# A change to a kernel

A Trainium2 kernel in raw Bass. Each change is traced through the code before it is run; then its result is given, and at the end why.

## The inputs

The reference program's inputs, by name, type and shape:

~~~text
x: float32 [12500, 64]
src: int32 [200000]
dst: int32 [200000]
edge_attr_64: float32 [200000, 64]
edge_weight1: float32 [200000, 1]
L0_gnn_We1: float32 [64, 64]
L0_gnn_be1: float32 [64]
L0_gnn_We2: float32 [64, 64]
L0_gnn_be2: float32 [64]
L0_gnn_Wn1: float32 [128, 128]
L0_gnn_bn1: float32 [128]
L0_gnn_Wn2: float32 [128, 64]
L0_gnn_bn2: float32 [64]
L0_gnn_Ws1: float32 [64, 64]
L0_gnn_bs1: float32 [64]
L0_gnn_Ws2: float32 [64, 64]
L0_gnn_bs2: float32 [64]
~~~

## The kernel

This version passes the check below. Parts that the changes do not touch are left out, as marked.

~~~python
from contextlib import ExitStack
import numpy as np
import concourse.bass as bass
from concourse import mybir
from concourse.alu_op_type import AluOpType as ALU
F32 = mybir.dt.float32
BF16 = mybir.dt.bfloat16
I32 = mybir.dt.int32
U8 = mybir.dt.uint8
ACT = mybir.ActivationFunctionType
AX_X = mybir.AxisListType.X
LN2 = float(np.log(2.0))
P = 128
PAIR = 2 * P
QUAD = 2 * PAIR
W = 64
RING = 4
# ... lines 18 to 24 stand in the diff
def steps(eng, first, last, peel, unroll, body, tail=0):
    start = first + peel
    assert start % unroll == 0
    stop = start + max(0, (last - tail - start) // unroll * unroll)
    for i in range(first, min(start, last)):
        body(i, i % unroll)
    if stop > start:
        with eng.Fori(start, stop - unroll + 1, unroll) as base:
            for u in range(unroll):
                body(base + u, u)
    for i in range(stop, last):
        body(i, i % unroll)
def per_ring(i, u, ring, count):
    if isinstance(i, int):
        return count * (i // ring + 1)
    return (i - u + ring) * (count // ring)
def gnn_layer(nc, x, src, dst, edge_attr, dist, We1, be1, We2, be2, Wn1, bn1, Wn2, bn2,
              Ws1, bs1, Ws2, bs2, out):
    N, D = x.shape
    E = src.shape[0]
    F = 2 * D
    assert D == 64 and F == P and N > P
    PB = 125
    GN = 4 * PB
    NG = N // GN
    NB = 4 * NG
    assert NG * GN == N
    NS = 5
    GS = NG // NS
    assert NS * GS == NG
    SB = -(-N // P)
    SB += SB % 2
    NQ = -(-E // QUAD)
    FULL = E // QUAD
    REM = E - FULL * QUAD
    REMP = REM - PAIR
    assert FULL == NQ - 1 and REMP > 0 and PAIR % REMP == 0 and REMP % 64 == 0
    NT = 4 * NQ
    RG = -(-NQ // P)
    RL = NQ - (RG - 1) * P
    assert RG > 1 and RL > 1
    STEPS = 8
    NODE0 = 206
    BACK = 4
    EARLY = NG - 3
    TAIL0 = NODE0 + STEPS * EARLY
    assert NODE0 % 2 == 0 and EARLY % 2 == 0 and TAIL0 + STEPS < NQ < TAIL0 + STEPS + 3
    def group_at(s):
        return EARLY + (s - TAIL0) // STEPS, (s - TAIL0) % STEPS
    def rows_of(g):
        return P if g < RG - 1 else RL
    with ExitStack() as ctx:
        ctx.enter_context(nc.allow_non_contiguous_dma(reason="small tables"))
        def sb(name, shape, dt=F32):
            return ctx.enter_context(nc.sbuf_tensor(name, shape, dt))
        def sem(name):
            return ctx.enter_context(nc.semaphore(name))
        rel_tab = nc.dram_tensor("rel_tab", (2, RG * P, PAIR), U8, kind="Internal").ap()
        b_tab = nc.dram_tensor("b_tab", (N, F), F32, kind="Internal").ap()
        w_tab = nc.dram_tensor("w_tab", (1, RG * P * 2), I32, kind="Internal").ap()
        ident = sb("ident", [P, P])
# ... lines 86 to 88 left out
        iota_p = sb("iota_p", [P, 1])
# ... lines 90 to 111 left out
        brow1 = sb("brow1", [P, QUAD], BF16)
        brow2 = sb("brow2", [P, QUAD], BF16)
        biasb = sb("biasb", [P, QUAD], BF16)
        rows_i = sb("rows_i", [P, 2, RG, QUAD], I32)
        rows_d = sb("rows_d", [P, RG, QUAD])
        rel_u8 = sb("rel_u8", [P, RG, QUAD], U8)
# ... lines 118 to 122 left out
        w_all = sb("w_all", [1, NQ * 2], I32)
        srcT = sb("srcT", [P, NT], I32)
        relT = sb("relT", [P, NT])
        cutT = sb("cutT", [P, NT])
        spanmax = sb("spanmax", [P, 1])
        flagf = sb("flagf", [1, 2])
        flag_i = sb("flag_i", [1, 2], I32)
        acc = sb("acc", [P, SB * P])
        xs = sb("xs", [P, NB, D])
# ... lines 132 to 141 stand in the diff
        lg = sb("lg", [P, 2, QUAD + PAIR])
        hid = sb("hid", [P, 2, QUAD + PAIR])
        gcut = sb("gcut", [P, 2, PAIR])
        msg = sb("msg", [P, 2, 4, D])
        rows_f = [rows_i[:, 0].bitcast(F32), rows_i[:, 1].bitcast(F32), rows_d]
# ... lines 147 to 153 stand in the diff
        lgn = sb("lgn", [P, 2 * PB])
        reln = sb("reln", [P, 2 * PB])
        hidn = sb("hidn", [P, 2 * PB])
        sq = sb("sq", [P, 4, D])
        svar, veps, lvar, rstd, rsq, rcor = (sb(n, [P, 4]) for n in ("svar", "veps", "lvar", "rstd", "rsq", "rcor"))
        ps = ctx.enter_context(nc.psum_tensor("ps", [P, 8, 512], F32))
        ps_xe, ps_s = ps[:, 4, :], ps[:, 7, :]
# ... lines 161 to 163 left out
        ps_iota = ps_s[:, 3 * P:3 * P + W]
        ps_h = ps[:, 0:2, 3 * P:3 * P + PB]
        ps_y = ps[0:PB, 2:4, 3 * P:4 * P]
        ld_src = [sem(f"ld_src{k}") for k in range(2)]
        ld_x = [sem(f"ld_x{k}") for k in range(NS)]
        ld_dst, ld_dist, ld_wn, ld_w, ld_bd, ld_b = (sem(n) for n in (
            "ld_dst", "ld_dist", "ld_wn", "ld_w", "ld_bd", "ld_b"))
        zeroed, rows_filled, consts, iotas, iota_f, dve_chain = (sem(n) for n in (
            "zeroed", "rows_filled", "consts", "iotas", "iota_f", "dve_chain"))
        src_rows, rel_rows, row_t, row_e = (sem(n) for n in ("src_rows", "rel_rows", "row_t", "row_e"))
        rel_ready, rel_stored, rel_begun, w_ready, w_stored, w_loaded = (sem(n) for n in (
            "rel_ready", "rel_stored", "rel_begun", "w_ready", "w_stored", "w_loaded"))
        span_ready, span_t, flag_ready = sem("span_ready"), sem("span_t"), sem("flag_ready")
# ... lines 177 to 186 stand in the diff
        g_wbc, g_dst, g_idx, g_begun, g_a, g_rel, g_src = (sem(n) for n in (
            "g_wbc", "g_dst", "g_idx", "g_begun", "g_a", "g_rel", "g_src"))
        g_oh, g_mm, g_add = ([sem(f"{n}{k}") for k in range(2)] for n in ("g_oh", "g_mm", "g_add"))
        x_sum, x_two, xc_ready = sem("x_sum"), sem("x_two"), sem("xc_ready")
        h_mm, h_abs, h_relu, h_exp, h_ln, h_b, y_mm, y_add, y_sq, y_sum, y_out, s_out = (sem(n) for n in (
            "h_mm", "h_abs", "h_relu", "h_exp", "h_ln", "h_b", "y_mm", "y_add", "y_sq", "y_sum", "y_out", "s_out"))
        v_eps, v_ln, r_exp, r_sq, r_cor, r_ready = (sem(n) for n in ("v_eps", "v_ln", "r_exp", "r_sq", "r_cor", "r_ready"))
# ... lines 194 to 204 left out
        def _(sp):
            def load_tail(t, to, done):
                sp.dma_start(to[0:RL - 1, RG - 1, :],
                             t[(RG - 1) * P * QUAD:FULL * QUAD].rearrange("(r e) -> r e", e=QUAD)).then_inc(done, 16)
                sp.dma_start(to[RL - 1:RL, RG - 1, 0:PAIR],
                             t[FULL * QUAD:FULL * QUAD + PAIR].rearrange("(r e) -> r e", r=1)).then_inc(done, 16)
                sp.dma_start(to[RL - 1:RL, RG - 1, PAIR:QUAD].rearrange("r (k e) -> r k e", e=REMP),
                             t[FULL * QUAD + PAIR:E].rearrange("(r e) -> r e", r=1).unsqueeze(1).broadcast_to(
                                 [1, PAIR // REMP, REMP])).then_inc(done, 16)
            def head(t, g0, g1):
                return t[g0 * P * QUAD:g1 * P * QUAD].rearrange("(g p e) -> p g e", p=P, e=QUAD)
            ed = dist.rearrange("e a -> (e a)")
            sp.dma_start(rows_i[:, 0, 0:1, :], head(src, 0, 1)).then_inc(ld_src[0], 16)
# ... lines 218 to 245 stand in the diff
            def load_x(n):
                some = slice(GS * n, GS * (n + 1))
                sp.dma_start(xs[0:PB, :, :].rearrange("p (g b) d -> p g (b d)", b=4)[:, some, :],
# ... lines 249 to 255 stand in the diff
            sp.dma_start(rows_i[:, 0, 1:RG - 1, :], head(src, 1, RG - 1)).then_inc(ld_src[1], 16)
            load_tail(src, rows_i[:, 0], ld_src[1])
            for g in range(NG):
                sp.wait_ge(sh_act, g + 1)
                sp.wait_ge(sh_dve, g + 1)
                sp.dma_start(b_tab[g * GN:(g + 1) * GN, :].rearrange("(p b) f -> p (b f)", b=4),
                             share[0:PB, g % SHARES, :, :].rearrange("p b f -> p (b f)")).then_inc(sh_st[g % SHARES], 16)
            for k in range(SHARES):
                sp.wait_ge(sh_st[k], 16 * len(range(k, NG, SHARES)))
# ... lines 265 to 289 stand in the diff
                sp.dma_start(rows, xs[0:PB, bass.ds(g * 4, 4), :].rearrange("p b d -> p (b d)")).then_inc(s_out, 16)
            general = general_of(sp)
# ... lines 292 to 313 stand in the diff
        @block.gpsimd
        def _(pool):
            pool.memset(ident[:, :], 0.0).then_inc(consts, 1)
            pool.wait_ge(consts, 1)
            pool.affine_select(out=ident[:, :], in_=ident[:, :], compare_op=ALU.not_equal, fill=1.0,
                               base=0, pattern=[[-1, P]], channel_multiplier=1).then_inc(consts, 1)
            pool.iota(iota_i[:, :], pattern=[[1, P]], base=0, channel_multiplier=0).then_inc(iotas, 1)
            pool.iota(iota_pi[:, :], pattern=[[1, 1]], base=0, channel_multiplier=1).then_inc(iotas, 1)
            def gather_rows(to, idx, done):
                for t in range(4):
                    pool.indirect_dma_start(to[:, t % 2, t // 2, :], None, x,
                                            bass.IndirectOffsetOnAxis(ap=idx[:, t:t + 1], axis=0)).then_inc(done, 16)
            def fast_step(q):
                if q % P == 0:
                    pool.wait_ge(row_e, 1 if q == 0 else 2 * RG + q // P + 1)
                if q >= ARING:
                    pool.wait_ge(xe_t, q - (ARING - 1))
                gather_rows(ga[:, q % ARING], srcT[:, 4 * q:4 * q + 4], s_ga[q % ARING])
            def general_step(q, u):
                pool.wait_ge(g_idx, q * 32 + 32)
                if reached(q, 1):
                    pool.wait_ge(xe_t, q)
                pool.sem_inc(g_begun, 1)
                gather_rows(ga[:, 0], gen_idx[:, 0:4], g_a)
                gather_rows(ga[:, 1], gen_idx[:, 4:8], g_a)
            for q in range(ARING):
                fast_step(q)
            general = general_of(pool)
            with pool.If(general):
# ... lines 343 to 345 left out
                steps(pool, 0, NQ, RING, RING, general_step, tail=1)
            with pool.Else():
                for q in range(ARING, NQ):
                    fast_step(q)
        @block.tensor
        def _(pe):
            pe.wait_ge(consts, 2)
            def transpose_rows(k, g, n):
# ... lines 354 to 356 left out
                for t in range(4):
                    first = (t // 2) * PAIR + t % 2
                    mm = pe.transpose(ps[:, 6 + n % 2, t * P:t * P + rows],
                                      rows_f[k][0:rows, g, first:first + PAIR - 1:2], ident[0:rows, 0:rows])
                mm.then_inc(row_t, 1)
            def turn(g):
# ... lines 363 to 365 left out
                for h in range(2):
                    mm = pe.transpose(ps_t[g % 2][:, h * PB:(h + 1) * PB],
                                      xs[0:PB, 4 * g + 2 * h:4 * g + 2 * h + 2, :].rearrange("p c d -> p (c d)"),
                                      ident[0:PB, 0:PB])
# ... lines 370 to 384 left out
            pe.transpose(ps[0:1, 5, 0:P], spanmax[:, 0:1], ident[:, :]).then_inc(span_t, 1)
# ... lines 386 to 391 left out
            for g in range(NG):
                if g + 1 < NG:
# ... lines 394 to 405 left out
            pe.wait_ge(shifted, 1)
            pe.matmul(ps[:, 7, 0:D], shift[:, 0, :], wn2[:, :], start=True, stop=True)
            pe.matmul(ps[:, 7, D:2 * D], shift[0:D, 1, :], we2s[:, :], start=True, stop=True)
            pe.matmul(ps[:, 7, 2 * D:3 * D], shift[0:D, 2, :], ws2[0:D, :], start=True, stop=True).then_inc(bias_mm, 1)
            pe.wait_ge(bias_ready, 1)
            pe.wait_ge(ld_bd, 16 * 4)
            pe.wait_ge(sh_act, NG)
# ... lines 413 to 424 stand in the diff
                mm.then_inc(xe_t, 1)
            def gates_in(u, slot):
                for j in range(2):
                    half = slice(j * D, (j + 1) * D)
                    for k in range(2):
                        mm = pe.matmul(ps[k * D:(k + 1) * D, 2 * (u % 2) + j, PAIR:PAIR + P], we1[half, :],
                                       xe[half, slot, 0, k * P:(k + 1) * P], start=True, stop=True)
                return mm
            def front(q, v, node=None):
                u, b = v % RING, v % BRING
                pe.wait_ge(xe_e, q + 1)
# ... lines 436 to 442 stand in the diff
                        weights, rows = (wn1[half, 0, :], xe[half, u % 2, 1, :]) if end == 0 else (bw[half, b, :], ohT[half, u % 2, :])
                        pe.matmul(ps[:, 2 * (u % 2) + k, 0:PAIR], weights, rows,
                                  start=(end == 0), stop=(end == 1), skip_group_check=True)
                if node is not None:
                    node_step(q, *node)
                gates_in(u, u % 2).then_inc(z_mm, 1)
            def mid(q, u, hg, ring):
                pe.wait_ge(hid_b, q + 1)
                if reached(q, ring):
# ... lines 452 to 457 left out
                for j in range(2):
                    mm = pe.matmul(gates[:, :, j, :], hid[:, u % 2, QUAD + j * P:QUAD + (j + 1) * P],
# ... lines 460 to 462 left out
            def back(q, u):
                pe.wait_ge(oh_b, q + 1 if isinstance(q, int) and q == NQ - 1 else q + 2)
                pe.wait_ge(msg_b, q + 1)
                if reached(q, 1):
                    pe.wait_ge(flushed, q)
                for j in range(2):
                    for k in range(2):
                        mm = pe.matmul(ps_s[k * D:(k + 1) * D, 0:W], msg[:, u % 2, 2 * k + j, :],
                                       oh[:, u, 2 * k + j, :], start=(j == 0), stop=(j == 1))
                mm.then_inc(sc_mm, 1)
            def node_hidden(g):
                sums = acc[:, bass.ds(g * GN, GN)].rearrange("f (p b) -> f b p", b=4)
# ... lines 475 to 479 left out
            def node_out(g):
                pe.wait_ge(h_b, g + 1)
                if reached(g, 1):
# ... lines 483 to 493 left out
            def fast_step(s, v, node=None):
                known = isinstance(s, int)
                u = v % RING
                if known and s == 0:
                    transposes(0, 0)
                if not known or s < NQ:
                    front(s, v, node)
                if not known or s + 1 < NQ:
                    transposes(s + 1, (v + 1) % ARING)
                if not known or s >= 3:
# ... lines 504 to 516 stand in the diff
                                          ga[:, end, j, :, :].rearrange("p k d -> p (k d)"), ident[:, :])
                mm.then_inc(xe_t, 1)
                pe.wait_ge(xe_e, q + 1)
                if reached(q, 2):
                    pe.wait_ge(hid_b, q - 1)
                for end in range(2):
                    for k in range(2):
                        half = slice(k * D, (k + 1) * D)
                        pe.matmul(ps[:, 2 * (u % 2) + k, 0:PAIR], wn1[half, end, :], xe[half, end, 1, :],
                                  start=(end == 0), stop=(end == 1), skip_group_check=True)
                gates_in(u, 0).then_inc(z_mm, 1)
                mid(q, u, ps_hg[0], 1)
                with pe.Fori(0, SB // 2) as b:
                    for k in range(2):
                        pe.wait_ge(msg_b, q + 1)
                        pe.wait_ge(g_oh[k], q * (SB // 2) + b + 1)
                        pe.wait_ge(g_add[1 - k], q * (SB // 2) + b + 1)
                        for t in range(4):
                            mm = pe.matmul(ps_s[0:D, 0:P], msg[:, u % 2, t, :], gen_oh[:, k, t, :],
                                           start=(t == 0), stop=(t == 3))
# ... lines 537 to 543 stand in the diff
                    node_out(g)
            with pe.Else():
                steps(pe, 0, NODE0, ARING, ARING, fast_step)
                with pe.Fori(0, EARLY - 1, 2) as g:
                    for u in range(2 * STEPS):
                        fast_step(g * STEPS + (NODE0 + u), (NODE0 + u) % ARING, (g + u // STEPS, u % STEPS))
                for s in range(TAIL0, NQ + 3):
                    fast_step(s, s % ARING, group_at(s))
                node_out(NG - 2)
                pe.wait_ge(flushed, NQ)
                node_hidden(NG - 1)
                node_out(NG - 1)
        @block.scalar
        def _(act):
# ... lines 558 to 585 left out
            for h, v in enumerate((bn2, be2)):
                act.dma_start(brow[:, h, :], row(v).broadcast_to([P, D])).then_inc(ld_b, 16)
            act.dma_start(bs2r[:, :], row(bs2).broadcast_to([P, D])).then_inc(ld_b, 16)
            act.wait_ge(iotas, 2)
            act.copy(iota_n[:, :], iota_i[:, :]).then_inc(iota_f, 1)
            for h in range(2):
                ins = act.activation(iota_p[h * W:(h + 1) * W, :], iota_pi[h * W:(h + 1) * W, :], ACT.Copy, bias=float(-W * h))
# ... lines 593 to 596 left out
            for k in range(2):
                act.dma_start(rel_tab[k].rearrange("(g p) e -> p g e", p=P),
# ... lines 599 to 603 left out
            act.dma_start(w_all[:, :], w_tab[:, 0:NQ * 2]).then_inc(w_loaded, 16)
            for g in range(NG):
                act.wait_ge(sh_mm, g + 1)
                if g >= SHARES:
                    act.wait_ge(sh_st[g % SHARES], 16 * (g // SHARES))
                act.copy(share[0:PB, g % SHARES, 0:4:2, :],
# ... lines 610 to 621 left out
            def evacuate(q, u):
                act.wait_ge(xe_t, q + 1)
                if reached(q, 2):
                    act.wait_ge(z_mm, q - 1)
                act.copy(xe[:, u % 2, :, :].rearrange("p h e -> p (h e)"), ps_xe[:, :]).then_inc(xe_e, 1)
            def sizes(q, u):
                act.wait_ge(z_mm, q + 1)
                if reached(q, 2):
                    act.wait_ge(hid_b, q - 1)
                z = ps[:, 2 * (u % 2):2 * (u % 2) + 2, :]
                act.activation(lg[:, u % 2, 0:QUAD].rearrange("p (k e) -> p k e", k=2), z[:, :, 0:PAIR],
                               ACT.Abs, bias=bn1c[:, 0:1]).then_inc(n_abs, 1)
                act.activation(lg[:, u % 2, QUAD:QUAD + PAIR].rearrange("p (j e) -> p j e", j=2), z[:, :, PAIR:PAIR + P],
                               ACT.Abs, bias=be1c[:, 0:1]).then_inc(e_abs, 1)
            def logs(q, u):
                ln_n, ln_e = lg[:, u % 2, 0:QUAD], lg[:, u % 2, QUAD:QUAD + PAIR]
# ... lines 638 to 645 left out
            def fast_step(q, u, node=None):
                if isinstance(q, int) and q == 0:
                    evacuate(0, 0)
                sizes(q, u)
                if node is not None and node[1] == 0:
                    node_sizes(node[0])
                if not isinstance(q, int) or q + 1 < NQ:
                    evacuate(q + 1, (u + 1) % RING)
                logs(q, u)
                if node is not None:
                    node_step(*node)
            def general_step(q, u):
                act.wait_ge(xe_t, q + 1)
                act.copy(xe[:, 0, :, :].rearrange("p h e -> p (h e)"), ps_xe[:, :])
                act.copy(xe[:, 1, 1, :], ps[:, 5, PAIR:2 * PAIR]).then_inc(xe_e, 1)
                sizes(q, u)
                logs(q, u)
# ... lines 663 to 671 left out
            def node_square(g):
                act.wait_ge(y_add, g + 1)
                act.activation(sq[0:PB, :, :], xs[0:PB, bass.ds(g * 4, 4), :], ACT.Square).then_inc(y_sq, 1)
# ... lines 675 to 687 left out
            with act.If(general):
                steps(act, 0, NQ, RING, RING, general_step, tail=1)
                with act.Fori(0, NG) as g:
# ... lines 691 to 694 left out
            with act.Else():
                steps(act, 0, NODE0, RING, RING, fast_step)
                with act.Fori(0, EARLY) as g:
                    for u in range(STEPS):
                        fast_step(g * STEPS + (NODE0 + u), (NODE0 + u) % RING, (g, u))
                for q in range(TAIL0, NQ):
                    fast_step(q, q % RING, group_at(q))
                node_square(NG - 2)
                node_sizes(NG - 1)
                node_log(NG - 1)
                node_root(NG - 2)
                node_square(NG - 1)
                node_root(NG - 1)
        @block.vector
        def _(dve):
# ... lines 710 to 728 left out
            for g in range(RG):
                past = P * g - (NODE0 - BACK)
                ins = dve.tensor_scalar(lim[:, g:g + 1], quad_f[:, :], GN / STEPS,
                                        GN / STEPS * past + GN + W - 1.0, ALU.mult, ALU.add)
            link(ins)
            link(dve.tensor_scalar(lim[:, :], lim[:, :], GN * (NG - 1) + W - 1.0, None, ALU.min))
# ... lines 735 to 739 left out
            link(dve.tensor_scalar(dmin[:, :, :], dmin[:, :, :], float(N - W), None, ALU.min))
            dve.tensor_copy(w_i[:, :, :], dmin[:, :, :]).then_inc(w_ready, 1)
            dve.tensor_tensor(dmax[:, :, 0, :], dmax[:, :, 0, :], dmin[:, :, :], ALU.subtract)
            link(dve.tensor_tensor(dmax[:, :, 1, :], lim[:, :].unsqueeze(2).broadcast_to([P, RG, 2]), dmin[:, :, :],
# ... lines 744 to 746 left out
            dve.tensor_tensor(drows, drows, dmin[:, :, :].unsqueeze(3).broadcast_to([P, RG, 2, PAIR]),
# ... lines 748 to 755 left out
            dve.tensor_scalar(flag_i[0:1, 0:1], flagf[0:1, 0:1], W - 0.5, None, ALU.is_gt).then_inc(flag_ready, 1)
# ... lines 757 to 765 left out
            for g in range(NG):
                if g + 1 < NG:
                    turned(g + 1)
                dve.wait_ge(sh_mm, g + 1)
                if g >= SHARES:
                    dve.wait_ge(sh_st[g % SHARES], 16 * (g // SHARES))
                dve.tensor_copy(share[0:PB, g % SHARES, 1:4:2, :],
# ... lines 773 to 784 left out
            link(dve.tensor_copy(ps_iota, iota_n[:, 0:W]))
            link(dve.tensor_copy(bsum[:, :, :, :], brow[:, :, :].unsqueeze(2).broadcast_to([P, 2, 4, D])))
# ... lines 787 to 800 left out
                half = slice(h * D, (h + 1) * D)
                dve.tensor_copy(ws1d[:, h, h, :], ws1[:, :])
                link(dve.tensor_scalar(ws2d[half, h, :], ws2[half, :], ws2m[half, 0:1], None, ALU.subtract))
            dve.wait_ge(iota_f, 2)
            dve.wait_ge(row_e, XCOLS)
            for p0, p1 in ((REMP // 2, 64), (64, P)):
                if p0 < p1:
# ... lines 808 to 818 stand in the diff
                    dve.wait_ge(sc_mm, q - 1)
                dve.tensor_tensor(oh[:, u, :, :], ps_iota.unsqueeze(1).broadcast_to([P, 4, W]),
                                  relT[:, quad_cols(q)].unsqueeze(2).broadcast_to([P, 4, W]), ALU.is_equal).then_inc(oh_b, 1)
            def hidden(q, u):
                dve.wait_ge(z_ln, q + 1)
                if reached(q, 2):
                    dve.wait_ge(hg_mm, q - 1)
                dve.scalar_tensor_tensor(
                    out=hid[:, u % 2, 0:QUAD].rearrange("p (k e) -> p k e", k=2),
                    in0=ps[:, 2 * (u % 2):2 * (u % 2) + 2, 0:PAIR], scalar=neg_b[:, 0:1],
                    in1=lg[:, u % 2, 0:QUAD].rearrange("p (k e) -> p k e", k=2), op0=ALU.max, op1=ALU.add)
                dve.scalar_tensor_tensor(
                    out=hid[:, u % 2, QUAD:QUAD + PAIR].rearrange("p (j e) -> p j e", j=2),
                    in0=ps[:, 2 * (u % 2):2 * (u % 2) + 2, PAIR:PAIR + P], scalar=neg_b[:, 1:2],
                    in1=lg[:, u % 2, QUAD:QUAD + PAIR].rearrange("p (j e) -> p j e", j=2), op0=ALU.max, op1=ALU.add).then_inc(hid_b, 1)
            def message(q, u, hg, scattered=sc_mm):
                dve.wait_ge(hg_mm, q + 1)
                dve.tensor_tensor(gcut[:, u % 2, :].rearrange("p (t d) -> p t d", d=D),
                                  hg[:, PAIR:2 * PAIR].rearrange("p (t d) -> p t d", d=D),
                                  cutT[:, quad_cols(q)].unsqueeze(2).broadcast_to([P, 4, D]),
                                  ALU.mult).then_inc(gc_b, 1)
                dve.wait_ge(gc_b, q + 1)
                if scattered is not None:
                    if reached(q, 2):
# ... lines 843 to 846 left out
            def flush(q, u):
                if isinstance(q, int):
                    firsts[:] = [dve.value_load(w_all[0:1, q * 2 + k:q * 2 + k + 1], min_val=0, max_val=N - W)
                                 for k in range(2)]
                else:
                    _, firsts[:] = nc.values_load_multi_w_load_instructions(
                        w_all[0:1, bass.ds(q * 2, 2)], engines=(mybir.EngineType.DVE,), min_val=0, max_val=N - W,
                        skip_runtime_bounds_check_because=IN_RANGE)
                dve.wait_ge(sc_mm, q + 1)
                if reached(q, 1):
                    dve.wait_ge(flushed, q)
                for k in range(2):
                    half = slice(k * D, (k + 1) * D)
# ... lines 860 to 867 stand in the diff
                if node is not None and node[1] == 4:
                    dve.wait_ge(z_ln, s)
                    node_add(node[0])
                if not known or 1 <= s <= NQ:
                    hidden(s - 1, (u - 1) % RING)
                if not known or 2 <= s <= NQ + 1:
                    message(s - 2, (u - 2) % RING, ps_hg[(u - 2) % 2])
# ... lines 875 to 881 stand in the diff
                    flush(s - 3, (u - 3) % RING)
            ACC3 = -(-SB * P // 3)
            def center(k):
                dve.tensor_reduce(xmean[0:PB, bass.ds(k * 4, 4)], xs[0:PB, bass.ds(k * 4, 4), :], AX_X,
                                  ALU.add).then_inc(x_sum, 1)
                dve.wait_ge(x_sum, k + 1)
                dve.scalar_tensor_tensor(out=xs[0:PB, bass.ds(k * 4, 4), :], in0=xs[0:PB, bass.ds(k * 4, 4), :],
                                         scalar=2.0, in1=bs2r[0:PB, :].unsqueeze(1).broadcast_to([PB, 4, D]),
                                         op0=ALU.mult, op1=ALU.add).then_inc(x_two, 1)
                dve.wait_ge(x_two, k + 1)
                dve.scalar_tensor_tensor(
                    out=xs[0:PB, bass.ds(k * 4, 4), :],
                    in0=xmean[0:PB, bass.ds(k * 4, 4)].unsqueeze(2).broadcast_to([PB, 4, D]),
                    scalar=-2.0 / D, in1=xs[0:PB, bass.ds(k * 4, 4), :], op0=ALU.mult, op1=ALU.add).then_inc(xc_ready, 1)
            def general_step(q, u):
                hidden(q, u)
                message(q, u, ps_hg[0], None)
                link2 = q * (SB // 2)
                dve.tensor_copy(gen_rel[:, 0, :], dstT[:, quad_cols(q)]).then_inc(g_rel, 1)
                with dve.Fori(0, SB // 2) as b:
                    for k in range(2):
                        done = q * SB + b * 2 + k + 1 + q
                        dve.wait_ge(g_rel, done)
                        dve.tensor_tensor(gen_oh[:, k, :, :], iota_n[:, :].unsqueeze(1).broadcast_to([P, 4, P]),
                                          gen_rel[:, k, :].unsqueeze(2).broadcast_to([P, 4, P]),
                                          ALU.is_equal).then_inc(g_oh[k], 1)
                        dve.tensor_scalar(gen_rel[:, 1 - k, :], gen_rel[:, k, :], float(P), None,
                                          ALU.subtract).then_inc(g_rel, 1)
                        dve.wait_ge(g_mm[k], link2 + b + 1)
                        dve.wait_ge(g_add[1 - k], link2 + b + 1)
                        cols = bass.ds((b * 2 + k) * P, P)
                        dve.tensor_tensor(acc[0:D, cols], acc[0:D, cols], ps_s[0:D, 0:P],
                                          ALU.add).then_inc(g_add[k], 1)
                dve.memset(flagf[0:1, 1:2], 0.0).then_inc(flushed, 1)
# ... lines 916 to 919 left out
            def node_add(g):
                dve.wait_ge(y_mm, g + 1)
                dve.wait_ge(xc_ready, g + 1)
                rows = xs[0:PB, bass.ds(g * 4, 4), :].rearrange("p (h c) d -> p c h d", c=2)
# ... lines 924 to 929 left out
            def node_scale(g):
# ... lines 931 to 939 left out
                rows = xs[0:PB, bass.ds(g * 4, 4), :]
                dve.tensor_tensor(rows, rows, a.unsqueeze(2).broadcast_to([PB, 4, D]), ALU.mult).then_inc(y_out, 1)
            def node_step(g, off):
                if off == 2:
                    node_hidden(g)
                if off == 6:
                    node_sum(g)
                if off == 7:
                    node_scale(g)
            dve.wait_ge(w_loaded, 16)
            general = general_of(dve)
# ... lines 951 to 956 stand in the diff
                    dve.tensor_tensor(dstT.rearrange("p (q k j) -> p q k j", k=2, j=2)[:, :, k],
                                      relT[:, :].rearrange("p (q k j) -> p q k j", k=2, j=2)[:, :, k],
                                      w_bc.rearrange("p (q c) -> p q c", c=2)[:, :, k:k + 1].broadcast_to([P, NQ, 2]),
                                      ALU.add).then_inc(g_dst, 1)
                dve.wait_ge(g_dst, 2)
                dve.tensor_copy(dst_i, dstT).then_inc(g_dst, 1)
                dve.memset(flagf[0:1, 1:2], 0.0).then_inc(g_add[1], 1)
                steps(dve, 0, NQ, RING, RING, general_step, tail=1)
                for k in range(NG):
                    center(k)
                with dve.Fori(0, NG) as g:
                    node_hidden(g)
                    node_add(g)
                    node_sum(g)
                    node_scale(g)
            with dve.Else():
                for s in range(RING):
                    if s == 3:
                        dve.wait_ge(acc_zeroed, 3)
# ... lines 976 to 991 stand in the diff
                node_scale(NG - 2)
                node_add(NG - 1)
                node_sum(NG - 1)
                node_scale(NG - 1)
_INS = ["x", "src", "dst", "edge_attr_64", "edge_weight1"] + [
    "L0_gnn_" + n for n in ("We1", "be1", "We2", "be2", "Wn1", "bn1", "Wn2", "bn2", "Ws1", "bs1", "Ws2", "bs2")]
def kernel(**inputs):
# ... lines 999 to 1013 left out
~~~

## The check

Each version is built for the chip and then run in the instruction-level simulator with its race detector on. The run must end, and the outputs must be finite and agree with the reference within bounds. A version can fail by a data race, a semaphore race, a deadlock, NaN or inf, wrong values, a read of memory that it has not written, or a refusal by the build. The simulator fills memory that was never written with NaN and refuses most reads of bytes that still belong to an earlier tile. The race detector takes semaphore waits and drains, with what follows from them, as order. Queue order serves between TensorE's matmuls and transposes, except in the row-tile case below; on another engine it does not order a compute instruction's write after an earlier compute instruction's read, whatever the distance. It also counts as data races, when nothing orders them, two engines on one PSUM bank and 32-partition quadrant, reads included; two matmuls from different row tiles of one tiling mode into one bank and quadrant; and two Pool instructions in which different Q7 cores both read or both write the same 16 partitions, the cores being counted from each operand's start partition. A wait on an engine's compute instruction covers its earlier compute instructions. Most reads of SBUF or PSUM bytes last written under another tensor's name are refused, padding included.

## Change 1, to the kernel above

~~~diff
--- before.py
+++ after.py
@@ -18,7 +18,8 @@
 ARING = 16
 EPS = 1e-5
 SHARES = 4
-BRING = 8
+LOAD = 4
+BRING = 2 * LOAD
 IN_RANGE = "windows' places are the least of N - W and of destinations, which are nodes"
 def reached(i, n):
     return not isinstance(i, int) or i >= n
@@ -132,10 +133,10 @@
         xmean = sb("xmean", [P, NB])
         xT = sb("xT", [P, 2, 2, PB])
         share = sb("share", [P, SHARES, 4, F])
-        ea = sb("ea", [P, RING, 2, P])
+        ea = sb("ea", [P, BRING, 2, P])
         ga = sb("ga", [P, ARING, 2, 2, D])
         bw = sb("bw", [P, BRING, F])
-        relb = sb("relb", [P, RING, PAIR], U8)
+        relb = sb("relb", [P, BRING, PAIR], U8)
         ohT = sb("ohT", [P, 2, PAIR])
         oh = sb("oh", [P, RING, 4, W])
         xe = sb("xe", [P, 2, 2, PAIR])
@@ -147,7 +148,7 @@
         w_bc = rows_i[:, 0].rearrange("p g e -> p (g e)")[:, 0:NQ * 2]
         dstT = rows_i[:, 1].rearrange("p g e -> p (g e)")[:, 0:NT].bitcast(F32)
         dst_i = rows_d[:, :, :].rearrange("p g e -> p (g e)")[:, 0:NT].bitcast(I32)
-        gen_flat = sb("gen_flat", [P, 10 * P])
+        gen_flat = share[:, :, :, :].rearrange("p s b f -> p (s b f)")
         gen_oh = gen_flat[:, 0:8 * P].rearrange("p (k t w) -> p k t w", k=2, w=P)
         gen_idx = gen_flat[:, 8 * P:8 * P + 8].bitcast(I32)
         gen_rel = gen_flat[:, 9 * P:9 * P + 8].rearrange("p (k t) -> p k t", k=2)
@@ -177,10 +178,10 @@
         acc_zeroed, shifted, bias_mm, bias_ready = (sem(n) for n in ("acc_zeroed", "shifted", "bias_mm", "bias_ready"))
         t_mm, t_e, sh_mm, sh_act, sh_dve = (sem(n) for n in ("t_mm", "t_e", "sh_mm", "sh_act", "sh_dve"))
         sh_st = [sem(f"sh_st{k}") for k in range(SHARES)]
-        s_ea = {k: sem(f"s_ea{k}") for k in range(0, RING, 2)}
+        s_ea = {k: sem(f"s_ea{k}") for k in range(0, BRING, LOAD)}
         s_ga = [sem(f"s_ga{k}") for k in range(ARING)]
-        s_bw = {k: sem(f"s_bw{k}") for k in range(0, BRING, 2)}
-        s_rel = {k: sem(f"s_rel{k}") for k in range(0, RING, 2)}
+        s_bw = {k: sem(f"s_bw{k}") for k in range(0, BRING, LOAD)}
+        s_rel = {k: sem(f"s_rel{k}") for k in range(0, BRING, LOAD)}
         xe_t, xe_e, oht_b, oh_b, z_mm, n_abs, e_abs, n_exp, e_exp, z_ln, hid_b, hg_mm, gc_b, msg_b, sc_mm, flushed = (
             sem(n) for n in ("xe_t", "xe_e", "oht_b", "oh_b", "z_mm", "n_abs", "e_abs", "n_exp", "e_exp", "z_ln", "hid_b",
                              "hg_mm", "gc_b", "msg_b", "sc_mm", "flushed"))
@@ -218,28 +219,29 @@
             sp.dma_start(rows_i[:, 1, 0:RG - 1, :], head(dst, 0, RG - 1)).then_inc(ld_dst, 16)
             sp.wait_ge(rows_filled, 1)
             load_tail(dst, rows_i[:, 1], ld_dst)
-            def load_ea(q, u):
-                if reached(q, RING):
-                    sp.wait_ge(xe_t, q - (RING - 2))
-                if isinstance(q, int) and q == NQ - 1:
-                    full = edge_attr[q * QUAD:q * QUAD + PAIR, :].rearrange("(p j) d -> p (j d)", j=2)
-                    sp.dma_start(ea[:, u, 0, :], full).then_inc(s_ea[u], 16)
-                    part = edge_attr[q * QUAD + PAIR:E, :].rearrange("(p j) d -> p (j d)", j=2)
-                    sp.dma_start(ea[0:REMP // 2, u, 1, :], part).then_inc(s_ea[u], 16)
-                else:
-                    two = edge_attr[bass.ds(q * QUAD, 2 * QUAD), :]
-                    sp.dma_start(ea[:, u:u + 2, :, :].rearrange("p q k c -> p (q k) c"),
-                                 two.rearrange("(m p j) d -> p m (j d)", p=P, j=2)).then_inc(s_ea[u], 16)
-            def load_rel(q, u):
-                if reached(q, RING):
-                    sp.wait_ge(oht_b, q - (RING - 2))
+            def load_ea(q, v):
+                if reached(q, BRING):
+                    sp.wait_ge(xe_t, q - LOAD)
+                n = min(LOAD, NQ - 1 - q) if isinstance(q, int) else LOAD
+                some = edge_attr[bass.ds(q * QUAD, n * QUAD), :]
+                sp.dma_start(ea[:, v:v + n, :, :].rearrange("p q k c -> p (q k) c"),
+                             some.rearrange("(m p j) d -> p m (j d)", p=P, j=2)).then_inc(s_ea[v], 16)
+                if n < LOAD:
+                    last = NQ - 1
+                    full = edge_attr[last * QUAD:last * QUAD + PAIR, :].rearrange("(p j) d -> p (j d)", j=2)
+                    sp.dma_start(ea[:, v + n, 0, :], full).then_inc(s_ea[v], 16)
+                    part = edge_attr[last * QUAD + PAIR:E, :].rearrange("(p j) d -> p (j d)", j=2)
+                    sp.dma_start(ea[0:REMP // 2, v + n, 1, :], part).then_inc(s_ea[v], 16)
+            def load_rel(q, v):
+                if reached(q, BRING):
+                    sp.wait_ge(oht_b, q - LOAD)
                     sp.sem_inc(rel_begun, 1)
-                sp.dma_start(relb[:, u:u + 2, :].rearrange("p q e -> p (q e)"),
-                             rel_tab[:, bass.ds(q, 2), :].rearrange("k q e -> k (q e)").unsqueeze(1).broadcast_to(
-                                 [2, W, 2 * PAIR])).then_inc(s_rel[u], 16)
+                sp.dma_start(relb[:, v:v + LOAD, :].rearrange("p q e -> p (q e)"),
+                             rel_tab[:, bass.ds(q, LOAD), :].rearrange("k q e -> k (q e)").unsqueeze(1).broadcast_to(
+                                 [2, W, LOAD * PAIR])).then_inc(s_rel[v], 16)
             def load_bw(q, v, firsts):
                 if reached(q, BRING):
-                    sp.wait_ge(z_mm, q - (BRING - 2))
+                    sp.wait_ge(z_mm, q - LOAD)
                 for n, first in enumerate(firsts):
                     sp.dma_start(bw[n % 2 * W:(n % 2 + 1) * W, v + n // 2, :],
                                  b_tab[bass.ds(first, W), :]).then_inc(s_bw[v], 16)
@@ -249,7 +251,7 @@
                              x.rearrange("(g p b) d -> p g (b d)", p=PB, b=4)[:, some, :]).then_inc(ld_x[n], 16)
             for n in range(NS):
                 load_x(n)
-            for q in range(0, RING, 2):
+            for q in range(0, BRING, LOAD):
                 load_ea(q, q)
             sp.dma_start(rows_f[2][:, 0:RG - 1, :], head(ed, 0, RG - 1)).then_inc(ld_dist, 16)
             load_tail(ed, rows_f[2], ld_dist)
@@ -265,25 +267,24 @@
             sp.wait_ge(w_loaded, 16)
             sp.wait_ge(rel_stored, 32)
             def fast_step(q, v):
-                if v % 2:
+                if v % LOAD:
                     return
-                u = v % RING
-                n = 1 if isinstance(q, int) and q == NQ - 1 else 2
+                n = min(LOAD, NQ - q) if isinstance(q, int) else LOAD
                 _, firsts = nc.values_load_multi_w_load_instructions(
                     w_all[0:1, bass.ds(q * 2, 2 * n)], engines=(mybir.EngineType.SP,), min_val=0, max_val=N - W,
                     skip_runtime_bounds_check_because=IN_RANGE)
-                load_rel(q, u)
+                load_rel(q, v)
                 load_bw(q, v, firsts)
-                if reached(q, RING):
-                    load_ea(q, u)
-            def general_step(q, u):
+                if reached(q, BRING):
+                    load_ea(q, v)
+            def general_step(q, v):
                 if reached(q, 1):
                     sp.wait_ge(g_a, q * 128)
                 sp.wait_ge(g_dst, 3)
                 sp.dma_start(gen_idx[:, 0:4], srcT[:, bass.ds(q * 4, 4)]).then_inc(g_idx, 16)
                 sp.dma_start(gen_idx[:, 4:8], dst_i[:, bass.ds(q * 4, 4)]).then_inc(g_idx, 16)
-                if u % 2 == 0 and reached(q, RING):
-                    load_ea(q, u)
+                if v % LOAD == 0 and reached(q, BRING):
+                    load_ea(q, v)
             def store(g):
                 sp.wait_ge(y_out, g + 1)
                 rows = out[bass.ds(g * GN, GN), :].rearrange("(p b) d -> p (b d)", b=4)
@@ -292,22 +293,22 @@
             with sp.If(general):
                 sp.wait_ge(g_src, 1)
                 sp.dma_start(w_bc, w_tab[:, 0:NQ * 2].broadcast_to([P, NQ * 2])).then_inc(g_wbc, 16)
-                steps(sp, 0, NQ, RING, RING, general_step, tail=1)
+                steps(sp, 0, NQ, BRING, BRING, general_step, tail=NQ % LOAD)
                 with sp.Fori(0, EARLY) as g:
                     store(g)
             with sp.Else():
-                for q in range(RING):
+                for q in range(BRING):
                     fast_step(q, q)
-                ahead = NODE0 + STEPS
-                steps(sp, RING, ahead, BRING - RING, BRING, fast_step)
+                ahead = NODE0 + STEPS + 2
+                assert ahead % LOAD == 0
+                steps(sp, BRING, ahead, 0, BRING, fast_step)
                 with sp.Fori(0, EARLY - 1) as g:
                     for u in range(STEPS):
                         fast_step(g * STEPS + (ahead + u), (ahead + u) % BRING)
                     store(g)
-                for q in range(TAIL0, NQ):
+                for q in range(TAIL0 + 2, NQ):
                     fast_step(q, q % BRING)
-                    if q == TAIL0 + STEPS - 1:
-                        store(EARLY - 1)
+                store(EARLY - 1)
             for g in range(EARLY, NG):
                 store(g)
             sp.wait_ge(s_out, 16 * NG)
@@ -413,12 +414,13 @@
             pe.wait_ge(sh_dve, NG)
             def transposes(q, v):
                 u = v % RING
-                pe.wait_ge(s_ea[u - u % 2], per_ring(q, u, RING, 16) + (16 if isinstance(q, int) and q == NQ - 1 else 0))
+                b = v % BRING
+                pe.wait_ge(s_ea[b - b % LOAD], per_ring(q, b, BRING, 16) + (32 if isinstance(q, int) and q == NQ - 1 else 0))
                 pe.wait_ge(s_ga[v], per_ring(q, v, ARING, 64))
                 if reached(q, 1):
                     pe.wait_ge(xe_e, q)
                 for k in range(2):
-                    pe.transpose(ps_xe[:, k * P:(k + 1) * P], ea[:, u, k, :], ident[:, :])
+                    pe.transpose(ps_xe[:, k * P:(k + 1) * P], ea[:, b, k, :], ident[:, :])
                 for j in range(2):
                     mm = pe.transpose(ps_xe[:, PAIR + j * P:PAIR + (j + 1) * P],
                                       ga[:, v, j, :, :].rearrange("p k d -> p (k d)"), ident[:, :])
@@ -436,7 +438,7 @@
                 if reached(q, 2):
                     pe.wait_ge(hid_b, q - 1)
                 pe.wait_ge(oht_b, q + 1)
-                pe.wait_ge(s_bw[b - b % 2], per_ring(q, b, BRING, 64) - (32 if isinstance(q, int) and q == NQ - 1 else 0))
+                pe.wait_ge(s_bw[b - b % LOAD], per_ring(q, b, BRING, 32 * LOAD) - (32 * (-NQ % LOAD) if isinstance(q, int) and q >= NQ // LOAD * LOAD else 0))
                 for end in range(2):
                     for k in range(2):
                         half = slice(k * D, (k + 1) * D)
@@ -504,13 +506,14 @@
                     back(s - 3, (u - 3) % RING)
                 if not known or 1 <= s <= NQ:
                     mid(s - 1, (u - 1) % RING, ps_hg[(u - 1) % 2], 2)
-            def general_step(q, u):
-                pe.wait_ge(s_ea[u - u % 2], per_ring(q, u, RING, 16) + (16 if isinstance(q, int) and q == NQ - 1 else 0))
+            def general_step(q, v):
+                u = v % RING
+                pe.wait_ge(s_ea[v - v % LOAD], per_ring(q, v, BRING, 16) + (32 if isinstance(q, int) and q == NQ - 1 else 0))
                 pe.wait_ge(g_a, q * 128 + 128)
                 if reached(q, 1):
                     pe.wait_ge(xe_e, q)
                 for k in range(2):
-                    pe.transpose(ps_xe[:, k * P:(k + 1) * P], ea[:, u, k, :], ident[:, :])
+                    pe.transpose(ps_xe[:, k * P:(k + 1) * P], ea[:, v, k, :], ident[:, :])
                 for end in range(2):
                     for j in range(2):
                         mm = pe.transpose(ps[:, 4 + end, PAIR + j * P:PAIR + (j + 1) * P],
@@ -537,7 +540,7 @@
                         mm.then_inc(g_mm[k], 1)
             general = general_of(pe)
             with pe.If(general):
-                steps(pe, 0, NQ, RING, RING, general_step, tail=1)
+                steps(pe, 0, NQ, BRING, BRING, general_step, tail=1)
                 pe.wait_ge(flushed, NQ)
                 with pe.Fori(0, NG) as g:
                     node_hidden(g)
@@ -808,11 +811,11 @@
                     link(dve.memset(cutT[p0:p1, NT - 2:NT], 0.0))
             def quad_cols(q):
                 return bass.ds(q * 4, 4)
-            def pick(q, u):
-                dve.wait_ge(s_rel[u - u % 2], per_ring(q, u, RING, 16))
+            def pick(q, b):
+                dve.wait_ge(s_rel[b - b % LOAD], per_ring(q, b, BRING, 16))
                 if reached(q, 2):
                     dve.wait_ge(z_mm, q - 1)
-                dve.tensor_scalar(ohT[:, u % 2, :], relb[:, u, :], iota_p[:, 0:1], None,
+                dve.tensor_scalar(ohT[:, b % 2, :], relb[:, b, :], iota_p[:, 0:1], None,
                                   ALU.is_equal).then_inc(oht_b, 1)
             def one_hot(q, u):
                 if reached(q, 2):
@@ -860,8 +863,9 @@
                     ins = dve.tensor_tensor(acc[half, bass.ds(firsts[k], W)], acc[half, bass.ds(firsts[k], W)],
                                             ps_s[half, 0:W], ALU.add)
                 ins.then_inc(flushed, 1)
-            def fast_step(s, u, node=None):
+            def fast_step(s, v, node=None):
                 known = isinstance(s, int)
+                u = v % RING
                 if known and s == 0:
                     pick(0, 0)
                     pick(1, 1)
@@ -875,7 +879,7 @@
                 if node is not None:
                     node_step(*node)
                 if not known or s + 2 < NQ:
-                    pick(s + 2, (u + 2) % RING)
+                    pick(s + 2, (v + 2) % BRING)
                 if not known or 1 <= s <= NQ:
                     one_hot(s - 1, (u - 1) % RING)
                 if not known or s >= 3:
@@ -951,6 +955,8 @@
             with dve.If(general):
                 dve.memset(acc[:, :], 0.0).then_inc(acc_zeroed, 1)
                 dve.wait_ge(acc_zeroed, 1)
+                for k in range(SHARES):
+                    dve.wait_ge(sh_st[k], 16 * len(range(k, NG, SHARES)))
                 dve.memset(flagf[0:1, 1:2], 0.0).then_inc(g_src, 1)
                 dve.wait_ge(g_wbc, 16)
                 for k in range(2):
@@ -976,16 +982,22 @@
                     fast_step(s, s)
                     if s < 3:
                         dve.memset(acc[:, s * ACC3:min((s + 1) * ACC3, SB * P)], 0.0).then_inc(acc_zeroed, 1)
-                with dve.Fori(1, NG + 1) as k:
-                    for u in range(RING):
-                        fast_step(k * RING + u, u)
-                    center(k - 1)
-                steps(dve, (NG + 1) * RING, NODE0, 0, RING, fast_step)
+                assert NG % 2 == 1 and 2 * RING == BRING
+                for s in range(RING, BRING):
+                    fast_step(s, s)
+                center(0)
+                with dve.Fori(1, NG // 2 + 1) as k:
+                    for u in range(BRING):
+                        fast_step(k * BRING + u, u)
+                        if u == RING - 1:
+                            center(2 * k - 1)
+                    center(2 * k)
+                steps(dve, (NG // 2 + 1) * BRING, NODE0, 0, BRING, fast_step)
                 with dve.Fori(0, EARLY) as g:
                     for u in range(STEPS):
-                        fast_step(g * STEPS + (NODE0 + u), (NODE0 + u) % RING, (g, u))
+                        fast_step(g * STEPS + (NODE0 + u), (NODE0 + u) % BRING, (g, u))
                 for s in range(TAIL0, NQ + 3):
-                    fast_step(s, s % RING, group_at(s))
+                    fast_step(s, s % BRING, group_at(s))
                 node_add(NG - 2)
                 node_sum(NG - 2)
                 node_hidden(NG - 1)
~~~

### Trace

1. The diff, in order:
   - Constants: `LOAD = 4`, `BRING = 2 * LOAD` (still 8).
   - Buffers: `ea` and `relb` go from 4 to 8 slots. `gen_flat` becomes a view of `share`.
   - Semaphores `s_ea`, `s_bw`, `s_rel`: keys 0 and 4, one per group of four quads.
   - SP: `load_ea`, `load_rel`, `load_bw` move four quads. Changed are the prologue, `fast_step`, `general_step`, the loop bounds and the place of `store`.
   - PE: `transposes`, the `s_bw` wait in `front`, `general_step` and its unroll.
   - DVE: `pick`, the slot argument of `fast_step`, `sh_st` waits in the general branch, the loop with `center`.

2. Numbers. `TAIL0 = 206 + 8*EARLY` with `EARLY` even is 14 mod 16, and NQ is `TAIL0 + 9` or `+ 10`. The old pair loader treats quad NQ-1 alone, so NQ is odd and is 7 mod 16. NG = 25 is taken as the worked case: EARLY = 22, TAIL0 = 382, NQ = 391, and RG*P is 512. NG odd is asserted.

3. Space. Per partition, `ea` grows by 4*2*128*4 = 4096 bytes and `relb` by 4*256 = 1024. `gen_flat` gave up 10*128*4 = 5120. The net growth is zero. `share` holds 2048 floats, and the view reaches 1160.

4. Does the aliased `gen_flat` race with the stores to `b_tab`? DVE now has `dve.wait_ge(sh_st[k], 16 * len(range(k, NG, SHARES)))` before it writes `gen_rel` and `gen_oh`. SP has the same waits before its `gen_idx` DMAs. Each store waits for `sh_act` and `sh_dve`, so the copies into `share` are behind it too. All bytes bear the name `share`. Closed by those waits.

5. `relb`. Loads at q = 0 and 4 are free. At q = 8, `sp.wait_ge(oht_b, q - LOAD)` asks 4, so picks 0..3 are done and slots 0..3 are free. `pick` waits `per_ring(q, b, 8, 16)`: q = 8 gives 32 on `s_rel[0]`, and the dynamic form gives (8-0+8)*2 = 32. At q = 388, rows 388..391 are read. Row 391 lies in the table, and the old load at q = 390 read rows 390 and 391 as well. Each fill is one DMA of 16, so the wait is for the whole fill.

6. `bw`. A full fill is eight DMAs, 128, and the dynamic wait is (q-b+8)*16. At q = 388, n = min(4, 3) = 3, hence six DMAs, 96. Group 4 was filled at 4, 12, ..., 380 (48 fills), so the total is 6144 + 96 = 6240. `front` for 388, 389, 390 waits 128*49 - 32*(-391 % 4) = 6272 - 32 = 6240. The refill gate `z_mm >= q - 4` frees exactly slots q-8..q-5. This count is exact for each quad of the group.

7. SP order. `ahead = 216`, a multiple of 8. `steps(sp, 8, 216, 0, 8, ...)` covers 8..215, the `Fori(0, 21)` covers 216..383, and the tail starts at TAIL0+2 = 384. Can `store(g)` block loads that it depends on? `node_scale(g)` comes at step 206+8g+7 = 213+8g, whose pick is 215+8g. Loads up to 223+8g precede the store. `store(21)` follows all loads. No cycle shows in the printed lines.

8. DVE order. Steps 0..3, 4..7, `center(0)`, then k = 1..12 cover 8..103 and centers 1..24, then 104 onward. The second argument equals s mod 8 throughout (104 and 206+u reduced), and `u = v % RING` restores the old slots. `(v + 2) % BRING` keeps q-b a multiple of 8. Closed.

9. `ea`, ordinary fills. `load_ea(8, 0)` waits `xe_t >= 4`, meaning transposes 0..3 are done, and writes slots 0..3. `transposes(8, 8)` has b = 0 and waits 32 on `s_ea[0]`. One DMA makes one fill of 16. At q = 200, dynamic, the wait is (200-0+8)*2 = 416 = 16*26. Exact.

10. `ea`, last fill. At q = 388, v = 4, n = min(4, 391-1-388) = 2. SP issues three DMAs with no wait between them:
    - quads 388 and 389 into slots 4 and 5, `.then_inc(s_ea[v], 16)`;
    - `full` into slot 6, the same semaphore;
    - `part` into slot 6, the same semaphore.

    The 48 earlier fills leave `s_ea[4]` at 768, and these three take it to 816.

11. Which values does PE wait for? `per_ring(q, b, BRING, 16) + (32 if isinstance(q, int) and q == NQ - 1 else 0)`. For 390: 784 + 32 = 816, all three DMAs. For 388 and 389: 784, a third of the increments in flight. Does 784 mean that the first DMA landed? Any 16 increments out of 48 reach it, from `full` or `part`, or from a mixture.

12. Does the SP queue order them? The Trainium skill's DMA page says that completion is not FIFO per issuing engine, and that two DMAs in flight on one semaphore let a wait pass before the first has landed. `part` covers 32 partitions and is far smaller than the two-quad DMA. No other wait in `transposes` concerns `ea`: `s_ga` is for gathers and `xe_e` for the evacuation of PSUM. Nothing in the code makes 784 identify the first DMA.

13. Was this already so before? Formerly quad 390 had u = 2 and a load of its own: two DMAs on `s_ea[2]`, and its only reader waited for both. Quads 388 and 389 had `s_ea[0]` with one DMA. The partial wait is new, arising from grouping the short last quad with two full ones under one semaphore.

14. The general branch uses the same `load_ea` at 388 (its SP loop ends at 384 and the remainder is unrolled to 390), and the same wait in PE's `general_step`. Both branches therefore meet the fault. `rel_begun` is incremented less often; the printed lines have no wait on it, and waits in left-out lines cannot be judged.

15. Weighing. Slots, counts and order agree elsewhere, and the aliasing is closed by `sh_st`. The wait of 784 on `s_ea[4]` for quads 388 and 389 can be met by increments of three unordered DMAs, on every run. The resulting hazard on `ea` slots 4 and 5 is a consequence of it, so a data race is the second candidate. The forecast is a semaphore race.

Verdict before the run: it fails with a semaphore race (chance of passing: 7 in 100).

### Result

The version failed with a semaphore race.

~~~text
SemaphoreRace: PE (I-10642) waits for semaphore $146 s_ea4 >= 784, which can be met by SP (I-989) (incremented it to 784) and also by SP (I-991) (incremented it to 816): on hardware the wait may pass after either.
~~~

## Trying a fix

Step 11 found this. I-989 took `s_ea4` to 784 and I-991 to 816, so 784 identifies no DMA. Quads 388 and 389 must wait for 816, like 390, in both `transposes` and PE's `general_step`.

~~~diff
--- before.py
+++ after.py
@@ -416,5 +416,5 @@
                 u = v % RING
                 b = v % BRING
-                pe.wait_ge(s_ea[b - b % LOAD], per_ring(q, b, BRING, 16) + (32 if isinstance(q, int) and q == NQ - 1 else 0))
+                pe.wait_ge(s_ea[b - b % LOAD], per_ring(q, b, BRING, 16) + (32 if isinstance(q, int) and q >= NQ // LOAD * LOAD else 0))
                 pe.wait_ge(s_ga[v], per_ring(q, v, ARING, 64))
                 if reached(q, 1):
@@ -509,5 +509,5 @@
             def general_step(q, v):
                 u = v % RING
-                pe.wait_ge(s_ea[v - v % LOAD], per_ring(q, v, BRING, 16) + (32 if isinstance(q, int) and q == NQ - 1 else 0))
+                pe.wait_ge(s_ea[v - v % LOAD], per_ring(q, v, BRING, 16) + (32 if isinstance(q, int) and q >= NQ // LOAD * LOAD else 0))
                 pe.wait_ge(g_a, q * 128 + 128)
                 if reached(q, 1):
~~~

Quads 388, 389 and 390 are Python integers in both PE branches, so each now waits for 816, the total of the last fill's three DMAs. SP issues them together behind `xe_t >= 384`, so the larger wait adds no cycle. Slots and space stay unchanged. The remaining risk is a second fault hidden by the first, perhaps in a left-out line that touches `share` or `rel_begun`; the printed `s_bw` and `s_rel` counts are whole. Chance of passing: 87 in 100.

The patched version passed the check.

The run confirms that waiting for the full total passes the check; the patched version was not run on a chip. The patch cures the fault, since 816 covers all three DMAs. It keeps the grouping and gives up one overlap: quads 388 and 389 now also wait for the two DMAs of quad 390. A semaphore of their own for `full` and `part` would also do.

## Why change 1 failed

Deciding rule: while DMAs are in flight together, even from one queue, a partial count on a semaphore that they share does not name a DMA. The Trainium skill's DMA page states it. Before the change, each wait on `s_ea` asked for everything then in flight on its semaphore: the short last quad had a fill of its own, and its only reader waited for both DMAs.

The results on a chip could be wrong: the same page reports stale reads on trn2 when DMAs in flight share a semaphore. Here `ea` slots 4 and 5 could be read early (not run).

The trace in hindsight. The forecast was right, and steps 10 to 12, which decide it, hold.

Step 9's dynamic form at q = 200 is met only on the general branch: on the fast branch PE unrolls steps 192 to 205, with the same count of 416.

Step 2's "NG = 25 is taken as the worked case" was an assumption. The message settles it: 784 is 49 fills, so the quad lies in 384 to 391, and it belongs to the last fill, the only one with more than one DMA on `s_ea4`; the asserts then leave 391 or 392, and step 2's odd NQ gives NQ = 391. Step 12's "`part` covers 32 partitions" rests on E: the asserts allow `REMP // 2` to be 32 or 64, and E = 200000 gives 32; the argument holds with either. Step 14 leaves `rel_begun` to unseen lines, and the passing run meets no fault there in the simulator. The consequent race on `ea` that step 15 names is gone in the patched version, where quads 388 and 389 wait for 816.

To carry over. When a change groups a short last load with full ones on one semaphore, recount the increments of that last group and check that every reader in it, not just the last, waits for the full total, unless the increments that its wait leaves out are ordered after the wait or after the increments that it counts.
